# Start-up of the attention stage: earlier second-quarter key and query loads, a later load of the second batch's x, and finer waits on the first score slots

A Trainium2 kernel in raw Bass, reviewed for correctness before it was run.

## The reference

~~~python
import numpy as np
import jax
import jax.numpy as jnp
def _softmax(x, axis=-1):
    return jax.nn.softmax(x, axis=axis)
def _gelu(x):
    return jax.nn.gelu(x, approximate=True)
def _silu(x):
    return jax.nn.silu(x)
def _sigmoid(x):
    return jax.nn.sigmoid(x)
def _layernorm(x, axis=-1, eps=1e-05):
    m = jnp.mean(x, axis=axis, keepdims=True)
    v = jnp.var(x, axis=axis, keepdims=True)
    return (x - m) / jnp.sqrt(v + eps)
def _scatter_add(tgt, idx, src, axis=0):
    return tgt.at[idx].add(src)
def _segment_sum(src, seg, n):
    return jax.ops.segment_sum(src, seg, n)
kernel_name = 'mk_xattn_ffn_d1_seqx_r4_e2babb'
def setup_inputs(seed: int=0):
    np.random.seed(seed)
    _w = jnp.asarray
    def _rec_inputs():
        import jax
        import jax.numpy as jnp
        _rk = jax.random.key(seed)
        x = -0.0002928 + 1 * jax.random.normal(jax.random.fold_in(_rk, 1), (8, 512, 256), jnp.float32)
        _lenS = 512 - jax.random.randint(jax.random.fold_in(_rk, 7), (8,), 0, max(1, 512 // 4) + 1, jnp.int32)
        _lenS2 = 1601 - jax.random.randint(jax.random.fold_in(_rk, 8), (8,), 0, max(1, 1601 // 4) + 1, jnp.int32)
        _ctx_1024P = jax.random.normal(jax.random.fold_in(_rk, 11), (8, 16, 256), jnp.float32)
        _ctx_1024c = jax.random.dirichlet(jax.random.fold_in(_rk, 511), 0.3 * jnp.ones((16,), jnp.float32), (8, 1601))
        _ctx_1024t = jnp.einsum('bsk,bkd->bsd', _ctx_1024c, _ctx_1024P)
        _ctx_1024t = _ctx_1024t * jax.lax.rsqrt(jnp.mean(jnp.square(_ctx_1024t)) + 1e-12) * 0.953939
        ctx_1024 = -1.39393e-06 + 0.999914 * (_ctx_1024t + 0.3 * jax.random.normal(jax.random.fold_in(_rk, 611), (8, 1601, 256), jnp.float32))
        return (x, ctx_1024)
    x, ctx_1024 = _rec_inputs()
    def _L0_xattn_setup():
        import jax, jax.numpy as jnp
        import numpy as np
        EMBED_DIM = 256
        NUM_HEADS = 16
        HEAD_DIM = EMBED_DIM // NUM_HEADS
        key = jax.random.key(seed)
        ks = jax.random.split(key, 7)
        B, S, E = (2, 512, EMBED_DIM)
        bound = float(np.sqrt(6.0 / (E + E)))
        mkw = lambda k: jax.random.uniform(k, (E, E), jnp.float32, -bound, bound)
        return {'query': jax.random.normal(ks[0], (B, S, E), jnp.float32), 'key': jax.random.normal(ks[1], (B, S, E), jnp.float32), 'value': jax.random.normal(ks[2], (B, S, E), jnp.float32), 'Wq': mkw(ks[3]), 'Wk': mkw(ks[4]), 'Wv': mkw(ks[5]), 'Wo': mkw(ks[6])}
    _L0_xattn_all = _L0_xattn_setup()
    _L0_xattn_in = {k: v for k, v in _L0_xattn_all.items() if k in ('Wq', 'Wk', 'Wv', 'Wo')}
    del _L0_xattn_all
    def _L0_ffn_setup():
        import jax, jax.numpy as jnp
        import numpy as np
        B, S, D = (4, 1024, 256)
        E, F_EXP = (16, 512)
        F_C = 2.0
        F_SH = 512
        key = jax.random.key(seed)
        ks = jax.random.split(key, 8)
        s = 0.02
        return {'hidden_states': jax.random.normal(ks[0], (B, S, D), jnp.float32), 'gate_w': jax.random.normal(ks[1], (E, D), jnp.float32) * s, 'Wg': jax.random.normal(ks[2], (E, F_EXP, D), jnp.float32) * s, 'Wu': jax.random.normal(ks[3], (E, F_EXP, D), jnp.float32) * s, 'Wd': jax.random.normal(ks[4], (E, D, F_EXP), jnp.float32) * s, 'Ws_g': jax.random.normal(ks[5], (F_SH, D), jnp.float32) * s, 'Ws_u': jax.random.normal(ks[6], (F_SH, D), jnp.float32) * s, 'Ws_d': jax.random.normal(ks[7], (D, F_SH), jnp.float32) * s}
    _L0_ffn_all = _L0_ffn_setup()
    _L0_ffn_in = {k: v for k, v in _L0_ffn_all.items() if k in ('gate_w', 'Wg', 'Wu', 'Wd', 'Ws_g', 'Ws_u', 'Ws_d')}
    del _L0_ffn_all
    return {'x': x, 'ctx_1024': ctx_1024, 'L0_xattn_Wq': _L0_xattn_in['Wq'], 'L0_xattn_Wk': _L0_xattn_in['Wk'], 'L0_xattn_Wv': _L0_xattn_in['Wv'], 'L0_xattn_Wo': _L0_xattn_in['Wo'], 'L0_ffn_gate_w': _L0_ffn_in['gate_w'], 'L0_ffn_Wg': _L0_ffn_in['Wg'], 'L0_ffn_Wu': _L0_ffn_in['Wu'], 'L0_ffn_Wd': _L0_ffn_in['Wd'], 'L0_ffn_Ws_g': _L0_ffn_in['Ws_g'], 'L0_ffn_Ws_u': _L0_ffn_in['Ws_u'], 'L0_ffn_Ws_d': _L0_ffn_in['Ws_d']}
def reference(x, ctx_1024, L0_xattn_Wq, L0_xattn_Wk, L0_xattn_Wv, L0_xattn_Wo, L0_ffn_gate_w, L0_ffn_Wg, L0_ffn_Wu, L0_ffn_Wd, L0_ffn_Ws_g, L0_ffn_Ws_u, L0_ffn_Ws_d):
    import jax
    import jax.numpy as jnp
    def _L0_xattn_ref(query, key, value, Wq, Wk, Wv, Wo):
        import jax, jax.numpy as jnp
        import numpy as np
        EMBED_DIM = 256
        NUM_HEADS = 16
        HEAD_DIM = EMBED_DIM // NUM_HEADS
        B, L, E = query.shape
        H, D = (NUM_HEADS, HEAD_DIM)
        scale = D ** (-0.5)
        q = (query @ Wq.T).reshape(B, L, H, D) * scale
        k = (key @ Wk.T).reshape(B, -1, H, D)
        v = (value @ Wv.T).reshape(B, -1, H, D)
        scores = jax.nn.sigmoid(jnp.einsum('blhd,bshd->bhls', q, k))
        o = jnp.einsum('bhls,bshd->blhd', scores, v).reshape(B, L, E)
        return o @ Wo.T
    def _L0_ffn_ref(hidden_states, gate_w, Wg, Wu, Wd, Ws_g, Ws_u, Ws_d):
        import jax, jax.numpy as jnp
        import numpy as np
        B, S, D = (4, 1024, 256)
        E, F_EXP = (16, 512)
        F_C = 2.0
        F_SH = 512
        b, s, d = hidden_states.shape
        e = gate_w.shape[0]
        cap = int(s * F_C / e)
        logits = jnp.einsum('bsd,ed->bse', hidden_states, gate_w)
        scores = jax.nn.softmax(logits, axis=-1).transpose(0, 2, 1)
        topk_w, topk_idx = jax.lax.top_k(scores, cap)
        x_tok = jnp.take_along_axis(hidden_states[:, None, :, :], topk_idx[..., None], axis=2)
        g = jnp.einsum('becd,efd->becf', x_tok, Wg)
        u = jnp.einsum('becd,efd->becf', x_tok, Wu)
        h = jax.nn.gelu(g, approximate=False) * u
        eo = jnp.einsum('becf,edf->becd', h, Wd) * topk_w[..., None]
        offs = (jnp.arange(b) * s)[:, None, None]
        flat_idx = (topk_idx + offs).reshape(-1)
        flat = jnp.zeros((b * s, d), hidden_states.dtype)
        flat = flat.at[flat_idx].add(eo.reshape(-1, d))
        out = flat.reshape(b, s, d)
        gs = jnp.einsum('bsd,fd->bsf', hidden_states, Ws_g)
        us = jnp.einsum('bsd,fd->bsf', hidden_states, Ws_u)
        shared = jnp.einsum('bsf,df->bsd', jax.nn.gelu(gs, approximate=False) * us, Ws_d)
        return out + shared
    x = x + _L0_xattn_ref(_layernorm(x, axis=-1), ctx_1024, ctx_1024, L0_xattn_Wq, L0_xattn_Wk, L0_xattn_Wv, L0_xattn_Wo)
    x = x + _L0_ffn_ref(_layernorm(x, axis=-1), L0_ffn_gate_w, L0_ffn_Wg, L0_ffn_Wu, L0_ffn_Wd, L0_ffn_Ws_g, L0_ffn_Ws_u, L0_ffn_Ws_d)
    return x
_drawn_inputs = setup_inputs
def setup_inputs(seed=0):
    import zlib
    import numpy as np
    out = dict(_drawn_inputs(seed))
    spreads = {}
    factors = {'L0_ffn_gate_w': 35.734,
     'L0_ffn_Wg': 39.435,
     'L0_ffn_Wu': 32.223,
     'L0_ffn_Wd': 33.429,
     'L0_ffn_Ws_g': 21.642,
     'L0_ffn_Ws_u': 8.0,
     'L0_ffn_Ws_d': 8.0}
    for name, (base, spread) in spreads.items():
        noise = np.random.default_rng([zlib.crc32(name.encode()), seed]).standard_normal(out[name].shape)
        drawn = base * np.exp(spread * noise) if base else spread * noise
        out[name] = jnp.asarray(drawn.astype(out[name].dtype))
    for name, factor in factors.items():
        out[name] = (out[name] * factor).astype(out[name].dtype)
    return out
~~~

## The kernel before

This version passed the check below.

Parts that the change does not touch are left out, as marked.

~~~python
from contextlib import ExitStack
import concourse.bass as bass
from concourse import mybir
from concourse.alu_op_type import AluOpType as ALU
F32 = mybir.dt.float32
F32R = mybir.dt.float32r
I32 = mybir.dt.int32
U32 = mybir.dt.uint32
ACT = mybir.ActivationFunctionType
AX_X = mybir.AxisListType.X
P = 128
B, S, D = 8, 512, 256
T = 1601
TP = T + 1
H, HD = 16, 16
KC = D // P
TT = S // P
NST = -(-T // P)
CHUNK = 512
NCH = -(-TP // CHUNK)
SCALE = HD ** -0.5
QUARTERS = 4 * B
QPB = 4 * NST
QUADS = QPB * B
GROUPS = 2 * NST
RING = 5
KEY_RING = 3
KEY_PART = (0, 1, 0)
QUERY_PART = (0, 0, 1)
STACK = HD * len(KEY_PART)
ROWS = P // 2
STACK_DMAS = 16 * 2 * len(KEY_PART)
TURN = 32
BLOCKS = P // TURN
PLACE_DMAS = 16 * BLOCKS ** 2
DIRECT_ROWS = 2
E, F, CAP = 16, 512, 64
FT = F // P
SETS = E + 1
UNITS = B + E
EPS = 1e-5
WQ, WK, WV, WO = range(4)
def key_rows(st):
    return min(P, T - P * st)
def chunk_of(kc):
    s0 = CHUNK * kc
    return s0, min(CHUNK, TP - s0), range(s0 // P, min(NST, (s0 + CHUNK) // P))
def quad_of(n):
    quarter, st = divmod(n, NST)
    return quarter // 4, quarter // 2 % 2, quarter % 2, st
BEFORE = [("T", 0, 0), ("T", 0, 1), ("K", 0, 0, 0), ("Q", 0, 0), ("V", 0, 0, 0), ("V", 0, 0, 1),
          ("K", 0, 1, 0), ("K", 0, 0, 1), ("V", 0, 1, 0), ("V", 0, 1, 1), ("K", 0, 1, 1)]
FIRST = BEFORE[:4]
BANK_AFTER = {("V", 0, 1, 0): ("T", 0, 0), ("V", 0, 1, 1): ("T", 0, 1), ("K", 0, 1, 1): ("K", 0, 1, 0)}
BY_ACT = [task for task in BEFORE if task[0] != "V"]
# ... lines 56 to 75 left out
OPENING = ("SSTSSWSSTWSSTSWSSTSWSSTSWSSSWWSSWSTTSSSWWSSTSWSSTSWSSSWWWSSTSWSSSWWSTSTSSWSSWSTSTSSWWSSSWW"
           "STSTSSWWSSSWWSTSWSSSWWSTSWSSTSWSSTSWSSTSWSSTSWSSTSWSSSWWSTTSTSWSSSWWSSSWWSSTSWSSSWWSSSWWSS")
EACH = ("SSWWSSTSWSSSWWSTSTSSWWSSTSSWSSSWWSSTSSWSSSWWSSTSWSSSWWSTSTSSWWSSSWWSSSWWSSTSWSSTSWSSSWWSTS"
        "WSSSWWSSSWWSTSWSSTSWSSTSWSSSWTWSSTSWSSTSWSSTSWSSSWWSTTSSWSTSWSSSWWSSSWWSSTSWSSSWWSSSWWSS")
CLOSING = ("SSSWWSSSWWSSTSSWSSSWWSSTSSWSSWSSWSSWSSWSWSSWSSWSSWSSWSSWSSWSSWSWSSWSSWSSWSWSSWSSWSSWSWSSWS"
           "SWSSWTSSWSSWSSWSSWSWSSWSSWSSWSSWSSWSSWSSWSSWSSWSSWSSWSSWSSWSSWSSWSSWSSWW")
def steps():
    out, pair, tile = [], 0, 0
    for b in range(B):
        mine, products = [], iter(beside(b))
        for what in (OPENING if b == 0 else EACH if b + 1 < B else CLOSING):
            if what == "S":
                mine.append(("S", pair))
                pair += 1
            elif what == "W":
                mine.append(("W", tile))
                tile += 1
            else:
                mine.append(("T", next(products)))
        assert next(products, None) is None
        out.append(mine)
    assert pair == 2 * QUADS and tile == QUADS
    return out
STEPS = steps()
ORDER = BEFORE + [which for b in range(B) for what, which in STEPS[b] if what == "T"]
AFTER = [("O", B - 1, 0), ("O", B - 1, 1), ("N", B - 1, 0), ("N", B - 1, 1), ("G", B - 1)]
ORDER += AFTER
COUNT = {task: i + 1 for i, task in enumerate(ORDER)}
KEY_ORDER = [task for task in ORDER if task[0] == "K"]
DIRECT = [("K", 0, 0, kc) for kc in range(NCH)]
WRITTEN = [task for task in KEY_ORDER if task not in DIRECT]
SLOTS = 3
FIRST_SLOT = 1
IN_RING = [which for b in range(B) for _, which in
           [s for s in STEPS[b] if s[0] == "S" or (s[0] == "T" and s[1][0] != "G")]]
SLOT = {x: (i + FIRST_SLOT) % SLOTS for i, x in enumerate(IN_RING)}
LEFT = {x: IN_RING[i - SLOTS] if i >= SLOTS else BEFORE[-1] for i, x in enumerate(IN_RING)}
HALVED = [task for task in IN_RING if not isinstance(task, int) and task[0] in "KQ"]
LAST_OF = {(b, kc): [t for t in ORDER if (t[0] == "K" and t[1::2] == (b, kc)) or t[:3] == ("V", b, kc)][-1]
           for b in range(B) for kc in range(NCH)}
def keys_loaded(quarter):
    slot = quarter % KEY_RING
    return STACK_DMAS * sum(q % KEY_RING == slot for q in range(1, quarter + 1))
def parts_written(buf, i):
    return 16 * len(WRITTEN[:i][buf::2])
def split_of(i):
    return i + 1 if i < 2 else 2 * i
class Count:
    def __init__(self):
        self.n = 0
    def up(self):
        self.n += 1
        return 1
    def now(self):
        return self.n
def piece(n, i):
    if n + 1 < UNITS:
        return i, slice(0, S)
    return i % FT, slice(S // 2 * (i // FT), S // 2 * (i // FT + 1))
def wait_past(engine, sem, value):
    if value > 0:
        engine.wait_ge(sem, value)
def build(nc, x, ctx_t, w_attn, gate_t, w_gu, w_d, out):
    with ExitStack() as keep:
        def sem(name):
            return keep.enter_context(nc.semaphore(name))
        def dram(name, shape, dt):
            return nc.dram_tensor(name, shape, dt, kind="Internal").ap()
        def sbuf(stack):
            return lambda name, shape, dt=F32: stack.enter_context(nc.sbuf_tensor(name, shape, dt))
        key_scr = [[dram(f"key_scr{p}{g}", (2, P, TP), F32) for g in range(2)] for p in range(2)]
        query_scr = [[dram(f"query_scr{p}{g}", (2, P, S), F32) for g in range(2)] for p in range(2)]
        resid_scr = dram("resid_scr", (B, P, TT, D), F32)
# ... lines 149 to 193 left out
        with ExitStack() as stage_a:
            sa = sbuf(stage_a)
            ctx_raw = [sa(f"ctx_raw{i}", [P, KC, CHUNK]) for i in range(2)]
            ctx_hi = sa("ctx_hi", [P, KC, CHUNK], F32R)
            ctx_lo = sa("ctx_lo", [P, KC, CHUNK], F32R)
            key_parts = [sa(f"key_parts{i}", [P, 2, CHUNK], F32R) for i in range(2)]
            query_parts = [sa(f"query_parts{i}", [P, 2, S], F32R) for i in range(2)]
            values = [sa("values0", [P, NST, 2, 4, 2 * HD])]
            values.append(sa("values1", [P, NST, 2, 4, 2 * HD]))
            keys = [sa(f"keys{i}", [P, 2, TP + 2], F32R) for i in range(KEY_RING)]
            queries = [sa(f"queries{i}", [P, 2, 2, S], F32R) for i in range(2)]
            with ExitStack() as early_stage:
                ctx_next = [sbuf(early_stage)(f"ctx_next{i}", [P, KC, CHUNK], F32R) for i in range(2)]
            probs = sa("probs", [P, RING, 4, S])
            ctx_tail = [sa(f"ctx_tail{i}", [P, KC, TP - CHUNK * (NCH - 1)], F32R) for i in range(2)]
            gate_out = sa("gate_out", [P, P])
            whole = sa("whole", [P, S])
# ... lines 211 to 241 left out
        score = [keep.enter_context(nc.psum_tensor(f"score{i}", [P, 2, S], F32)) for i in range(3)]
        acc = keep.enter_context(nc.psum_tensor("acc", [P, S], F32))
        misc = keep.enter_context(nc.psum_tensor("misc", [P, S], F32))
        sums_bank = [acc, misc]
        first_bank = dict(zip(BEFORE, (score[0][:, 0, :], score[0][:, 1, :], score[1][:, 0, :], score[2][:, 0, :],
                                       score[1][:, 1, :], score[2][:, 1, :], misc[:], acc[:],
                                       score[0][:, 0, :], score[0][:, 1, :], misc[:])))
# ... lines 249 to 258 left out
        gate_in = sem("gate_in")
        w_split = sem("w_split")
        gates_in = sem("gates_in")
        w_first_hi = sem("w_first_hi")
        w_late_lo = sem("w_late_lo")
        ctx_first_hi = sem("ctx_first_hi")
        ln_first = sem("ln_first")
        first_hi = sem("first_hi")
        first_queries_in = sem("first_queries_in")
        first_copies_in = sem("first_copies_in")
        mask_step = sem("mask_step")
        ctx_in = [sem(f"ctx_in{i}") for i in range(2)]
        ctx_split = sem("ctx_split")
        x_in = sem("x_in")
        x_again_in = sem("x_again_in")
        ln_step = sem("ln_step")
        xn_ready = sem("xn_ready")
        norm_ready = sem("norm_ready")
        norm_turned = sem("norm_turned")
        norm_placed = sem("norm_placed")
        norm_split = sem("norm_split")
        split_step = sem("split_step")
        misc_full = sem("misc_full")
        misc_copied = sem("misc_copied")
        direct_written = sem("direct_written")
        key_written = [sem(f"key_written{i}") for i in range(2)]
        first_keys_in = [sem(f"first_keys_in{i}") for i in range(NCH)]
        keys_in = [sem(f"keys_in{i}") for i in range(KEY_RING)]
        query_written = [sem(f"query_written{i}") for i in range(2)]
        queries_in = [sem(f"queries_in{i}") for i in range(2)]
        scores_done = sem("scores_done")
        probs_done = sem("probs_done")
        quad_done = sem("quad_done")
        acc_copied = sem("acc_copied")
        halves_added = sem("halves_added")
        o_split = sem("o_split")
        post_stored = sem("post_stored")
        nt_stored = sem("nt_stored")
        set_in = [sem(f"set_in{i}") for i in range(2)]
        set_hi = sem("set_hi")
        set_split = sem("set_split")
        tok_in = [sem(f"tok_in{i}") for i in range(2)]
        resid_read = [sem(f"resid_read{i}") for i in range(2)]
        g_full = sem("g_full")
        u_full = sem("u_full")
        gelu_done = sem("gelu_done")
        hidden_done = sem("hidden_done")
        hid_hi_done = sem("hid_hi_done")
        hid_split = sem("hid_split")
        d_full = sem("d_full")
        d_copied = sem("d_copied")
        scaled = sem("scaled")
        tok_full = sem("tok_full")
        tok_copied = sem("tok_copied")
        turned = sem("turned")
# ... lines 314 to 323 left out
        SHARED_OUT = 16 * (B // 2)
        W2 = (w_hi, w_lo)
        PRODUCTS = ((0, 0), (0, 1), (1, 0))
        FIRST_PRODUCTS = ((0, 0), (1, 0), (0, 1))
        STORE = 32
# ... lines 329 to 331 left out
        def _(sp):
# ... lines 333 to 341 left out
            def write_keys(task):
# ... lines 343 to 346 left out
                if task in DIRECT:
                    sp.dma_start(to, direct_parts[kc][:, :, 0:n].bitcast(F32)).then_inc(direct_written, 16)
                    return
                buf = WRITTEN.index(task) % 2
                sp.dma_start(to, key_parts[buf][:, :, 0:n].bitcast(F32)).then_inc(key_written[buf], 16)
            def keys_written(task):
                if task in DIRECT:
                    sp.wait_ge(direct_written, 16 * len(DIRECT))
                    return
                done = WRITTEN.index(task) + 1
                for buf in range(2):
                    wait_past(sp, key_written[buf], parts_written(buf, done))
            def read_keys(quarter, s0, n, arrived):
                b, half, e, _ = quad_of(NST * quarter)
                for j, part in enumerate(KEY_PART):
                    for g in range(2):
                        sp.dma_start(
                            keys[quarter % KEY_RING][stack_rows(j, g), :, s0:s0 + n].bitcast(F32),
                            key_scr[b % 2][half][part, scratch_rows(e, g), s0:s0 + n]
                            .rearrange("(r h) s -> r h s", r=HD)).then_inc(arrived, 16)
            def stack_keys(quarter):
                b, half, _, _ = quad_of(NST * quarter)
                keys_written(("K", b, half, NCH - 1))
                wait_past(sp, scores_done, GROUPS * (quarter - KEY_RING + 1))
                read_keys(quarter, 0, TP, keys_in[quarter % KEY_RING])
            def write_queries(b, half):
                sp.wait_ge(misc_copied, COUNT["Q", b, half])
                sp.dma_start(query_scr[b % 2][half].rearrange("j p s -> p j s"),
                             query_parts[half][:].bitcast(F32)).then_inc(query_written[half], 16)
            def stack_queries(b, half):
                sp.wait_ge(query_written[half], 16 * (b + half))
                wait_past(sp, scores_done, GROUPS * (4 * (b - 1) + 2 * half + 2))
                for j, part in enumerate(QUERY_PART):
                    for g in range(2):
                        for e in range(2):
# ... lines 382 to 385 left out
            def load_resid_a(b):
                if b:
                    sp.wait_ge(post_stored, STORE * b)
                else:
                    sp.wait_ge(direct_written, 16 * len(DIRECT))
                    sp.wait_ge(first_keys_in[2], STACK_DMAS)
                sp.dma_start(resid[:], x_rows[b]).then_inc(x_again_in, 16)
            def load_x(b):
                sp.wait_ge(misc_copied, COUNT["T", b - 1, KC - 1])
                sp.dma_start(xn[:], x_rows[b]).then_inc(x_in, 16)
# ... lines 396 to 400 left out
            def store_norm_t(b):
                if b + 1 < B:
                    sp.wait_ge(norm_split, b + 1)
                else:
                    sp.wait_ge(misc_copied, COUNT["N", b, KC - 1])
                for part, tile in enumerate((nt_hi, nt_lo)):
                    sp.dma_start(norm_t_scr[part][b], tile[:].bitcast(F32)).then_inc(nt_stored, 16)
            def place_gates(b):
# ... lines 409 to 412 left out
                                 ).then_inc(gates_in, 16)
            def place_keys(kc, parts=(0, 1)):
                s0, n, _ = chunk_of(kc)
                for j, part in enumerate(KEY_PART):
                    for g in range(2 if part in parts else 0):
                        sp.dma_start(
                            keys[0][stack_rows(j, g), :, s0:s0 + n].bitcast(F32),
                            direct_parts[kc][scratch_rows(0, g), part, 0:n].bitcast(F32)
                            ).then_inc(first_keys_in[kc], 16)
            def first_keys(kc):
                task = ("K", 0, 0, kc)
                if task in BEFORE:
                    sp.wait_ge(first_hi, BY_ACT.index(task) + 1)
                    place_keys(kc, (0,))
                    sp.wait_ge(misc_copied, COUNT[task])
                    place_keys(kc, (1,))
                else:
                    sp.wait_ge(misc_copied, COUNT[task])
                    place_keys(kc)
            def second_queries():
                sp.wait_ge(misc_copied, COUNT["Q", 0, 0])
                for j, part in enumerate(QUERY_PART):
                    for g in range(2):
                        sp.dma_start(queries[0][stack_rows(j, g), 1, :, :].bitcast(F32),
                                     query_parts[0][scratch_rows(1, g), part, :].bitcast(F32)
                                     ).then_inc(queries_in[0], 16)
            first_keys(0)
            write_keys(("K", 0, 1, 0))
            first_keys(1)
            write_keys(("K", 0, 1, 1))
            for kc in range(2):
                write_keys(("K", 0, 0, kc))
            load_x(1)
            for b in range(B):
                for what, which in STEPS[b]:
                    if what == "S" and which == 2 * QPB // 2:
                        load_resid_a(0)
                    if what == "S" and b:
                        q = which % (2 * QPB) / 2
                        if q == 0:
                            stack_queries(b, 1)
                            stack_keys(4 * b + 2)
                        if q == NST:
                            store_norm(b - 1)
                            stack_keys(4 * b + 3)
                        if q == 24:
                            store_norm_t(b - 1)
                            load_resid_a(b)
                    if what == "T":
                        task = which
                        if task[:3] == ("K", 0, 0):
                            first_keys(task[3])
                            write_keys(task)
                            if task[3] == NCH - 1:
                                second_queries()
                                stack_keys(1)
                        elif task[0] == "K":
                            write_keys(task)
                            if task == ("K", 0, 1, NCH - 1):
                                stack_keys(2)
                        elif task[0] == "Q":
                            write_queries(*task[1:])
                            if task[1] and task[2] == 0:
                                stack_queries(task[1], 0)
                        elif task[0] == "T" and task[2] == KC - 1 and task[1] + 1 < B:
                            load_x(task[1] + 1)
                        elif task == ("G", b - 1):
                            place_gates(b - 1)
                        if task == ("Q", 0, 1):
                            stack_queries(0, 1)
                        if task == ("V", 1, 0, 1):
                            stack_keys(3)
                        if task == ("K", b + 1, 1, NCH - 1):
                            stack_keys(4 * b + 4)
                            stack_keys(4 * b + 5)
            def load_weights(s, slot):
                sp.dma_start(gu_raw[slot][:].rearrange("p w k f -> p (w k) f"),
                             w_gu[s].rearrange("w (k p) f -> p (w k) f", p=P)
                             ).then_inc(set_in[slot], 16)
                sp.dma_start(d_raw[slot][:], w_d[s].rearrange("(t p) d -> p t d", p=P)
                             ).then_inc(set_in[slot], 16)
            def load_tokens(b):
                for part, tile in enumerate((tok_hi, tok_lo)):
                    sp.dma_start(tile[b % 2][:].bitcast(F32), norm_t_scr[part][b]).then_inc(tok_in[b % 2], 16)
            def load_resid(b):
                sp.dma_start(resid_in[b % 2][:], resid_scr[b]).then_inc(resid_read[b % 2], 16)
            sp.wait_ge(misc_copied, COUNT["V", B - 1, NCH - 1, 0])
            keys_written(KEY_ORDER[-1])
            for half in range(2):
                sp.wait_ge(query_written[half], 16 * (B - 1 + half))
# ... lines 503 to 769 left out
        def _(dve):
# ... lines 771 to 854 left out
            def query_chunk(task):
# ... lines 856 to 861 left out
                if (b, half) == (1, 0):
                    dve.wait_ge(first_queries_in, STACK_DMAS - 32)
                    dve.wait_ge(first_copies_in, 32)
                    dve.wait_ge(queries_in[0], STACK_DMAS)
                else:
                    wait_past(dve, query_written[half], 16 * (b - 1 + half))
# ... lines 868 to 892 left out
            def norm_apply(to, of, ready):
                dve.wait_ge(ln_step, ln.now())
                if to is norm:
                    dve.wait_ge(first_keys_in[1], STACK_DMAS)
                for t in range(TT):
                    last = dve.tensor_scalar(to[:, t, :], of[:, t, :], mv[:, t, 0:1], rs[:, t:t + 1],
                                             ALU.subtract, ALU.mult)
                last.then_inc(ready, 1)
            def first_sums(b):
                dve.wait_ge(x_in, 16 * (b + 1))
                norm_sums(xn)
            def acc_out(quarter):
                _, half, e, _ = quad_of(NST * quarter)
                bank = sums_bank[quarter % 2]
                dve.wait_ge(quad_done, NST * (quarter + 1))
                if e == 0:
                    wait_past(dve, o_split, quarter // 2)
                    dve.tensor_scalar(o_sum[:], bank[:], mine[:, 0:1], None, ALU.mult
                                      ).then_inc(acc_copied, 1)
                    return
                dve.wait_ge(acc_copied, quarter)
                dve.scalar_tensor_tensor(out=o_sum[:], in0=bank[:], scalar=mine[:, 1:2], in1=o_sum[:],
                                         op0=ALU.mult, op1=ALU.add).then_inc(acc_copied, 1)
                dve.wait_ge(acc_copied, quarter + 1)
                if quarter == 1:
                    dve.wait_ge(direct_written, 16 * len(DIRECT))
                    dve.wait_ge(first_keys_in[0], STACK_DMAS)
                    dve.wait_ge(first_keys_in[NCH - 1], STACK_DMAS)
                dve.tensor_copy(o_hi[:, half, :], o_sum[:]).then_inc(split_step, s.up())
                dve.wait_ge(split_step, s.now())
# ... lines 923 to 1267 left out
        def _(pe):
            ROW_TILES = [slice(ROWS * e, ROWS * (e + 1)) for e in range(2)]
# ... lines 1270 to 1280 left out
            def value_product(task, bank):
# ... lines 1282 to 1284 left out
                for i, st in enumerate(tiles[2 * two:2 * two + 2]):
                    n, s0 = key_rows(st), P * (st - tiles[0])
                    for j, (a, c) in enumerate(PRODUCTS):
                        for k in range(KC):
                            for e, rows in enumerate(ROW_TILES):
                                mm = pe.matmul(bank[0:n, e, D * i:D * (i + 1)],
                                               parts_of_ctx(b, kc)[a][rows, k, s0:s0 + n], W2[c][rows, WV, k, :],
                                               start=(j == 0 and k == 0), stop=(j == 2 and k == KC - 1))
                return mm
            def query_halves(half, bank):
                for j, (a, c) in enumerate(PRODUCTS):
                    for k in range(KC):
                        for e, rows in enumerate(ROW_TILES):
                            mm = pe.matmul(bank[:, e, :], W2[a][rows, WQ, k, P * half:P * (half + 1)],
                                           (nt_hi, nt_lo)[c][rows, k, :],
                                           start=(j == 0 and k == 0), stop=(j == 2 and k == KC - 1))
                return mm
            def turned_halves(tile, k, bank):
                for t in range(TT):
                    for e, rows in enumerate(ROW_TILES):
                        mm = pe.transpose(bank[:, e, ROWS * t:ROWS * (t + 1)], tile[rows, t, P * k:P * (k + 1)],
                                          ident[rows, rows])
                return mm
            def out_halves(b, t2, bank):
                pe.wait_ge(o_split, 2 * (b + 1))
                for t in range(2 * t2, 2 * t2 + 2):
                    for j, (a, c) in enumerate(PRODUCTS):
                        for g in range(2):
                            for e, rows in enumerate(ROW_TILES):
                                mm = pe.matmul(bank[:, e, D * (t % 2):D * (t % 2 + 1)],
                                               (o_hi, o_lo)[a][rows, g, P * t:P * (t + 1)], W2[c][rows, WO, g, :],
# ... lines 1316 to 1321 left out
            def out_product(b, t2):
                pe.wait_ge(o_split, 2 * (b + 1))
                for t in range(2 * t2, 2 * t2 + 2):
                    for j, (a, c) in enumerate(PRODUCTS):
                        for g in range(2):
                            mm = pe.matmul(misc[:, D * (t % 2):D * (t % 2 + 1)],
# ... lines 1328 to 1330 left out
            def gate_product(b):
# ... lines 1332 to 1334 left out
                else:
                    of = [(k, part[:, k, :].bitcast(F32).rearrange("p (t i q) -> p t i q", i=BLOCKS, q=TURN))
                          for part in (nt_hi, nt_lo) for k in range(KC)]
                for i, (k, tokens) in enumerate(of):
                    for t in range(TT):
                        mm = pe.matmul(misc[TURN * t:TURN * (t + 1), 0:P], gate[:, k, :], tokens[:, t, :, :],
                                       start=(i == 0), stop=(i == len(of) - 1))
                return mm
            def wait_slot(which):
                left = LEFT[which]
                if isinstance(left, int):
                    pe.wait_ge(probs_done, left + 1)
# ... lines 1347 to 1350 left out
            def whole_keys(task, bank):
                _, b, half, kc = task
                _, n, _ = chunk_of(kc)
                pe.wait_ge(ctx_split, split_of(NCH * b + kc))
                for j, (a, c) in enumerate(PRODUCTS):
                    for k in range(KC):
                        mm = pe.matmul(bank[:, 0:n], W2[a][:, WK, k, P * half:P * (half + 1)],
# ... lines 1358 to 1360 left out
            def whole_values(task, bank):
                _, b, kc, two = task
                pe.wait_ge(ctx_split, split_of(NCH * b + kc))
                tiles = chunk_of(kc)[2]
                for i, st in enumerate(tiles[2 * two:2 * two + 2]):
                    s0 = P * (st - tiles[0])
                    for j, (a, c) in enumerate(PRODUCTS):
                        for k in range(KC):
                            mm = pe.matmul(bank[:, D * i:D * (i + 1)], parts_of_ctx(b, kc)[a][:, k, s0:s0 + P],
# ... lines 1370 to 1377 left out
            def product(task):
                kind, b = task[:2]
                if task in FIRST:
                    pe.wait_ge(xn_ready, b + 1)
                    transposed(xn, task[2], first_bank[task]).then_inc(misc_full, 1)
                    return
                if task in IN_RING:
                    wait_slot(task)
                    bank = score[SLOT[task]]
# ... lines 1387 to 1395 left out
                elif kind == "O" and b + 1 < B:
                    if b == 0 and task[2] == 0:
                        pe.wait_ge(w_split, 3)
                        pe.wait_ge(gate_in, 16)
                    mm = out_halves(b, task[2], bank)
                elif kind == "O":
                    if task[2]:
                        pe.wait_ge(misc_copied, COUNT[task] - 1)
                    mm = out_product(b, task[2])
                elif kind == "N":
                    pe.wait_ge(misc_copied, COUNT[task] - 1)
                    pe.wait_ge(norm_ready, b + 1)
                    mm = transposed(norm, task[2], misc)
                else:
                    if b + 1 < B:
                        pe.wait_ge(acc_copied, 4 * (b + 1) + 2)
                    else:
                        pe.wait_ge(misc_copied, COUNT[task] - 1)
                    mm = gate_product(b)
                mm.then_inc(misc_full, 1)
            def scores(k):
                n, pair = divmod(k, 2)
                b, half, e, st = quad_of(n)
                quarter, rows = n // NST, key_rows(st)
                if pair == 0:
                    if quarter == 0 and st % (CHUNK // P) == 0:
                        pe.wait_ge(first_keys_in[P * st // CHUNK], STACK_DMAS)
                    if quarter and st == 0:
                        pe.wait_ge(keys_in[quarter % KEY_RING], keys_loaded(quarter))
                    if st == 0 and (e == 0 or quarter == 1):
                        wait_queries(b, half, e)
                wait_slot(k)
                for g in range(2):
                    of = slice(ROWS * g, ROWS * g + STACK)
                    mm = pe.matmul(score[SLOT[k]][0:rows, g, :],
                                   keys[quarter % KEY_RING][of, pair, P * st:P * st + rows],
                                   queries[half][of, e, pair, :], start=True, stop=True)
                mm.then_inc(scores_done, 1)
            def wait_queries(b, half, e):
                if (b, half, e) == (0, 0, 0):
                    pe.wait_ge(first_queries_in, STACK_DMAS - 32)
                    pe.wait_ge(first_copies_in, 32)
                elif half == 0:
                    pe.wait_ge(queries_in[0], 2 * STACK_DMAS * b + STACK_DMAS)
                else:
                    pe.wait_ge(queries_in[1], 2 * STACK_DMAS * (b + 1))
            def weighted_sum(n):
                b, half, e, st = quad_of(n)
                rows = key_rows(st)
                pe.wait_ge(probs_done, 2 * n + 2)
                if st == 0:
                    wait_past(pe, acc_copied, n // NST - 1)
                    if n // NST < 2:
                        pe.wait_ge(misc_copied, len(BEFORE))
                    if n // NST % 4 == 3 and b:
                        pe.wait_ge(misc_copied, COUNT["G", b - 1])
                if n < NST and st % 2 == 0:
                    pe.wait_ge(misc_copied, COUNT["V", 0, P * st // CHUNK, st // 2 % 2])
                if n % QPB == 0 and n:
                    pe.wait_ge(misc_copied, COUNT["V", b, NCH - 1, 0])
                for c in range(4):
                    mm = pe.matmul(sums_bank[n // NST % 2][32 * c:32 * (c + 1), :], values[b % 2][0:rows, st, half, c, :],
                                   probs[0:rows, (n + 1) % RING, c, :], start=(st == 0), stop=(st == NST - 1))
                mm.then_inc(quad_done, 1)
            def first_part(bank, w, of, j):
# ... lines 1461 to 1466 left out
            pe.wait_ge(const_ready, IDENTITY)
            for _ in range(EARLY):
                pe.matmul(misc[:, 0:P], ident[:], ident[:], start=True, stop=True)
            pe.wait_ge(w_first_hi, 1)
# ... lines 1471 to 1487 left out
            pe.wait_ge(w_late_lo, 2)
            for task in BEFORE[len(FIRST):]:
                early_product(task)
            for b in range(B):
# ... lines 1492 to 1499 left out
            def up(n, par, slot, quarters):
                for f in quarters:
                    of, cols = piece(n, f)
                    for w, bank, full in ((0, g_bank, g_full), (1, u_bank, u_full)):
                        wait_past(pe, (gelu_done, hidden_done)[w], FT * n + f - 1)
                        for j, (a, b) in enumerate(PRODUCTS):
                            for k in range(KC):
                                mm = pe.matmul(bank[:, f % 2, cols],
# ... lines 1508 to 1512 left out
            def down(n, par, slot):
                pe.wait_ge(hid_split, FT * (n + 1))
                for t2 in range(2):
# ... lines 1516 to 1519 left out
                    for t in range(2 * t2, 2 * t2 + 2):
                        for j, (a, b) in enumerate(PRODUCTS):
                            for f in range(FT):
                                mm = pe.matmul(d_bank[:, t2, D * (t % 2):D * (t % 2 + 1)],
# ... lines 1524 to 1527 left out
            def last_down(n, par, slot, t):
                pe.wait_ge(scaled, 2 * (n - B))
                for f in range(FT):
                    pe.wait_ge(hid_split, FT * n + FT * (t // 2) + (FT - 1 if f + 1 < FT else FT))
                    for j, (a, b) in enumerate(PRODUCTS):
                        mm = pe.matmul(last_bank[t], (hid_hi, hid_lo)[a][par][:, f, P * t:P * (t + 1)],
                                       (d_hi, d_lo)[b][slot][:, f, :],
# ... lines 1535 to 1558 left out
            for n in range(2, B):
# ... lines 1560 to 1576 left out
                if n == 6:
                    pe.wait_ge(soft_step, CHOICE_DONE)
                    for i, table in enumerate((top_row, top_w)):
                        pe.transpose(t_bank[i][:, 0:P], table[:].rearrange("p i c -> p (i c)"),
                                     ident[:]).then_inc(tok_full, tf.up())
                    assert tf.n == TABLES
                if n == B - 1:
                    pe.wait_ge(tok_copied, TABLES)
                    transpose_rows(0, 0)
                up(n, par, 0, (2, 3))
            def expert(e, par):
                n, slot = e + B, 1 - par
                pe.wait_ge(set_split, 2 * e + 3)
                if e < DIRECT_ROWS:
                    pe.wait_ge(tok_copied, TABLES + KC * e + KC)
                else:
                    pe.wait_ge(tok_split, e + 1 - DIRECT_ROWS)
                up(n, par, slot, (0, 1))
                if e + 1 < DIRECT_ROWS:
                    transpose_rows(e + 1, 1 - par)
                pe.wait_ge(set_split, 2 * e + 2)
                down(n - 1, 1 - par, 1 - slot)
                up(n, par, slot, (2, 3))
            for e in range(E):
                expert(e, e % 2)
            up(UNITS - 1, 1, 0, (4, 5))
            pe.wait_ge(set_split, 2 * SETS)
            last_down(UNITS - 1, 1, 0, 0)
            up(UNITS - 1, 1, 0, (6, 7))
            for t in range(1, TT):
                last_down(UNITS - 1, 1, 0, t)
IDENTITY = 4
EARLY = 20
SOFT_SUB = 2
SOFT_DONE = SOFT_SUB + E // 4 - 1 + 4
CHOICE_DONE = SOFT_DONE + 3 * (CAP // 8) + 3
TABLES = 4
def kernel(x, ctx_1024, L0_xattn_Wq, L0_xattn_Wk, L0_xattn_Wv, L0_xattn_Wo, L0_ffn_gate_w,
           L0_ffn_Wg, L0_ffn_Wu, L0_ffn_Wd, L0_ffn_Ws_g, L0_ffn_Ws_u, L0_ffn_Ws_d):
    import numpy as np
    import concourse.bacc as bacc
    from concourse.bass_utils import run_bass_kernel_spmd
    f32 = np.float32
    ctx_t = np.zeros((B, D, TP), f32)
    ctx_t[:, :, :T] = np.asarray(ctx_1024).transpose(0, 2, 1)
    gate_up = [np.stack([np.asarray(g).T, np.asarray(u).T]) for g, u in
               [(L0_ffn_Ws_g, L0_ffn_Ws_u)] + [(L0_ffn_Wg[e], L0_ffn_Wu[e]) for e in range(E)]]
    downs = [np.asarray(d).T for d in [L0_ffn_Ws_d] + [L0_ffn_Wd[e] for e in range(E)]]
    by_tile = lambda w: np.asarray(w).reshape(2, 2, 2, 2, HD, D).transpose(0, 3, 2, 4, 1, 5).reshape(D, D)
    arrays = {
        "x": np.asarray(x).reshape(B * S, D),
        "ctx_t": ctx_t,
        "w_attn": np.stack([w.T for w in (by_tile(L0_xattn_Wq), by_tile(L0_xattn_Wk),
                                    np.asarray(L0_xattn_Wv), np.asarray(L0_xattn_Wo))]),
        "gate_t": np.asarray(L0_ffn_gate_w).T,
        "w_gu": np.stack(gate_up),
        "w_d": np.stack(downs),
    }
    arrays = {k: np.ascontiguousarray(v) for k, v in arrays.items()}
    nc = bacc.Bacc("TRN2", target_bir_lowering=False, num_devices=1)
    args = [nc.dram_tensor(k, v.shape, mybir.dt.from_np(v.dtype), kind="ExternalInput").ap()
            for k, v in arrays.items()]
    out = nc.dram_tensor("out", (B * S, D), F32, kind="ExternalOutput").ap()
# ... lines 1640 to 1643 left out
~~~

## The change

The change shortens the opening of the attention pipeline. Quarter 1's stacked keys are fetched in two pieces: the first `AHEAD` = 1024 columns as soon as key chunks 0 and 1 are in `key_scr`, with their own semaphore `second_keys_in`, and the rest after the last chunk. The second query load moves ahead of the scratch stores, and the load of the next batch's x moves behind the urgent traffic. The first three users of the score ring now wait only for the early product that last held their slot, and the PE warm-up shrinks from 20 to 16 matmuls.

~~~diff
--- before.py
+++ after.py
@@ -102,15 +102,17 @@
 ORDER += AFTER
 COUNT = {task: i + 1 for i, task in enumerate(ORDER)}
 KEY_ORDER = [task for task in ORDER if task[0] == "K"]
 DIRECT = [("K", 0, 0, kc) for kc in range(NCH)]
+AHEAD = 2 * CHUNK
 WRITTEN = [task for task in KEY_ORDER if task not in DIRECT]
 SLOTS = 3
 FIRST_SLOT = 1
 IN_RING = [which for b in range(B) for _, which in
            [s for s in STEPS[b] if s[0] == "S" or (s[0] == "T" and s[1][0] != "G")]]
 SLOT = {x: (i + FIRST_SLOT) % SLOTS for i, x in enumerate(IN_RING)}
-LEFT = {x: IN_RING[i - SLOTS] if i >= SLOTS else BEFORE[-1] for i, x in enumerate(IN_RING)}
+LEFT = {x: IN_RING[i - SLOTS] for i, x in enumerate(IN_RING) if i >= SLOTS}
+LEFT.update(zip(IN_RING, (("V", 0, 0, 0), ("V", 0, 0, 1), ("V", 0, 1, 1))))
 HALVED = [task for task in IN_RING if not isinstance(task, int) and task[0] in "KQ"]
 LAST_OF = {(b, kc): [t for t in ORDER if (t[0] == "K" and t[1::2] == (b, kc)) or t[:3] == ("V", b, kc)][-1]
            for b in range(B) for kc in range(NCH)}
 def keys_loaded(quarter):
@@ -282,8 +284,9 @@
         misc_copied = sem("misc_copied")
         direct_written = sem("direct_written")
         key_written = [sem(f"key_written{i}") for i in range(2)]
         first_keys_in = [sem(f"first_keys_in{i}") for i in range(NCH)]
+        second_keys_in = sem("second_keys_in")
         keys_in = [sem(f"keys_in{i}") for i in range(KEY_RING)]
         query_written = [sem(f"query_written{i}") for i in range(2)]
         queries_in = [sem(f"queries_in{i}") for i in range(2)]
         scores_done = sem("scores_done")
@@ -436,14 +439,14 @@
                         sp.dma_start(queries[0][stack_rows(j, g), 1, :, :].bitcast(F32),
                                      query_parts[0][scratch_rows(1, g), part, :].bitcast(F32)
                                      ).then_inc(queries_in[0], 16)
             first_keys(0)
+            second_queries()
             write_keys(("K", 0, 1, 0))
             first_keys(1)
             write_keys(("K", 0, 1, 1))
             for kc in range(2):
                 write_keys(("K", 0, 0, kc))
-            load_x(1)
             for b in range(B):
                 for what, which in STEPS[b]:
                     if what == "S" and which == 2 * QPB // 2:
                         load_resid_a(0)
@@ -462,11 +465,15 @@
                         task = which
                         if task[:3] == ("K", 0, 0):
                             first_keys(task[3])
                             write_keys(task)
+                            if task[3] == 2:
+                                sp.wait_ge(direct_written, 32)
+                                read_keys(1, 0, AHEAD, second_keys_in)
                             if task[3] == NCH - 1:
-                                second_queries()
-                                stack_keys(1)
+                                load_x(1)
+                                keys_written(task)
+                                read_keys(1, AHEAD, TP - AHEAD, keys_in[1])
                         elif task[0] == "K":
                             write_keys(task)
                             if task == ("K", 0, 1, NCH - 1):
                                 stack_keys(2)
@@ -1419,9 +1426,11 @@
                 quarter, rows = n // NST, key_rows(st)
                 if pair == 0:
                     if quarter == 0 and st % (CHUNK // P) == 0:
                         pe.wait_ge(first_keys_in[P * st // CHUNK], STACK_DMAS)
-                    if quarter and st == 0:
+                    if quarter == 1 and st == 0:
+                        pe.wait_ge(second_keys_in, STACK_DMAS)
+                    if quarter and st == (AHEAD // P if quarter == 1 else 0):
                         pe.wait_ge(keys_in[quarter % KEY_RING], keys_loaded(quarter))
                     if st == 0 and (e == 0 or quarter == 1):
                         wait_queries(b, half, e)
                 wait_slot(k)
@@ -1605,9 +1614,9 @@
             up(UNITS - 1, 1, 0, (6, 7))
             for t in range(1, TT):
                 last_down(UNITS - 1, 1, 0, t)
 IDENTITY = 4
-EARLY = 20
+EARLY = 16
 SOFT_SUB = 2
 SOFT_DONE = SOFT_SUB + E // 4 - 1 + 4
 CHOICE_DONE = SOFT_DONE + 3 * (CAP // 8) + 3
 TABLES = 4
~~~

## The check

The check is the build for the chip, then a run in the instruction-level simulator with its race detector on. The run must end, and the outputs must be finite and agree with the reference within bounds. The ways it can end:

A. it passes
B. a data race: two accesses to the same memory (SBUF, PSUM or DRAM) that nothing orders, a PSUM bank conflict among them
C. a semaphore race: a wait that different increments can meet, or an increment or clear that is not ordered with a wait and can change what the wait sees
D. deadlock or hang: instructions wait on each other for ever, whether the build finds the cycle, the simulator stops, or the run times out
E. NaN or inf turns up in an output or on the way
F. wrong values: finite, but they differ from the reference by more than the check allows
G. a read of memory that was never written or still holds another tile's data, or an access out of bounds
H. the build refuses the kernel: no space, an operand or instruction that the hardware rules do not allow, or a check of the builder such as low-precision accumulation
I. the chip stops the program with an error

## The review, before the run

**Sizes.** `NCH` = 4, `NST` = 13, `STACK_DMAS` = 96, `len(DIRECT)` = 4, `GROUPS` = 26. `AHEAD` = 1024 covers key chunks 0 and 1 exactly, so key tiles 0 to 7.

**The early key read: least trust.** Four stores share `direct_written`, each adding 16: `("K", 0, 0, 0)` to `("K", 0, 0, 3)`. SP issues the stores of chunks 0 and 1 in its prologue. At task `("K", 0, 0, 2)` it runs `first_keys(2)`, then `write_keys(task)`, and only then `sp.wait_ge(direct_written, 32)`. Three stores, worth up to 48, have been issued by that wait. It means "chunks 0 and 1 have landed", but 16 from chunk 0 and 16 from chunk 2 also make 32. So do partial counts of all three.

The DMA page of the Trainium skill says a copy's 16 increments come from engines that finish independently. It also says completion is not FIFO per issuing engine, and that a later DMA sharing the semaphore can fill an earlier one's count.

Something else could still force stores 0 and 1 to finish before store 2 is issued. `first_keys(2)` waits only on `misc_copied`, and each chunk has its own `direct_parts[kc]`, so the copy of chunk 2 has no evident need to wait for an earlier store. Every other wait shown on `direct_written` asks for the full 64, where no ambiguity exists.

`key_written` is different. There are two semaphores, one per staging buffer, and reuse of a buffer should keep one store in flight on each. `direct_written` shows no such protection. The following `read_keys(1, 0, AHEAD, second_keys_in)` reads `key_scr[0][0]` columns 0 to 1023, so an early pass of the wait also reads unfinished DRAM. Waiting before `write_keys(task)`, or giving the first two stores their own semaphore, would close this.

**Second part of quarter 1.** `keys_written(task)` for chunk 3 waits for 64, which is the total. Safe.

**Counts for the new loads.** Each `read_keys` issues 6 DMAs, or 96. `second_keys_in` gets 96 and PE waits for 96 at st 0. `keys_in[1]` gets 96 and `keys_loaded(1)` is 96, awaited at st 8, whose first column is 1024. Quarter 4 then expects 192. Safe.

**Score slots.** `IN_RING[0..2]` take slots 1, 2 and 0.
- Slot 1 held `("K",0,0,0)` and `("V",0,0,0)`, slot 2 held Q and `("V",0,0,1)`, and slot 0 last held `("V",0,1,0)` and `("V",0,1,1)`.
- The new `LEFT` entries name the last occupant of each slot.
- `weighted_sum` still waits `misc_copied, len(BEFORE)` before `acc` or `misc` is reused.

**`probs` over `ctx_next`.** The early stage is closed before `probs` is allocated, so the two may overlap. PE issues all `BEFORE` matmuls ahead of the first score matmul, whose `scores_done` releases the first `probs` write. PE completes in order. Safe.

**Query move.** `second_queries()` keeps its wait on `COUNT["Q", 0, 0]`, and it still adds 96 to `queries_in[0]`. DVE still waits for that before reusing `query_parts[0]`.

**`load_x(1)`.** It now follows the wait for the copy of `("K",0,0,3)`. If DVE reached `first_sums(1)` before that copy, SP and DVE would block each other. The call site is left out, so this stays a smaller doubt. Overwriting `xn` later is otherwise harmless.

**Rest.** `EARLY` = 16 only shortens warm-up matmuls into `misc`. No arithmetic, dtype or shape changes. Column slices stay within `TP`.

Chances: A 9%, B 9%, C 70%, D 8%, E 0.5%, F 1%, G 1.5%, H 0.5%, I 0.5%.

Forecast: C.

## The result

The version failed with a semaphore race.

~~~text
SemaphoreRace: SP (I-99) waits for semaphore $130 direct_written >= 32, which can be met by SP (I-86) (incremented it to 16), SP (I-88) (incremented it to 32) and also by SP (I-88) (incremented it to 32), SP (I-97) (incremented it to 48): on hardware the wait may pass after either.
~~~

## The repair

A later version passed the same check. Against the failing version:

~~~diff
--- before.py
+++ after.py
@@ -459,22 +459,22 @@
                             store_norm(b - 1)
                             stack_keys(4 * b + 3)
                         if q == 24:
                             store_norm_t(b - 1)
                             load_resid_a(b)
                     if what == "T":
                         task = which
                         if task[:3] == ("K", 0, 0):
                             first_keys(task[3])
-                            write_keys(task)
                             if task[3] == 2:
                                 sp.wait_ge(direct_written, 32)
                                 read_keys(1, 0, AHEAD, second_keys_in)
+                            write_keys(task)
                             if task[3] == NCH - 1:
                                 load_x(1)
                                 keys_written(task)
                                 read_keys(1, AHEAD, TP - AHEAD, keys_in[1])
                         elif task[0] == "K":
                             write_keys(task)
                             if task == ("K", 0, 1, NCH - 1):
                                 stack_keys(2)
                         elif task[0] == "Q":
~~~

## Which parts matter

Each of these was run through the same check:

- only the part of the repair at lines 468 to 468 (from `write_keys(task)`) of the failing version: deadlocked ("DeadlockException: Deadlock detected! / simulate(): machine quiescent with 41 timeline(s) still parked — deadlock: /   core 0 I-113: parked on SemWait { wait: SyncWait { sync_type: semaphore, id: 130, ant_name: Some("direct_written"), wait_mode: sem_ge_imm, wait_value: Some(64), wait_reg: None }, receive_overhead_ns: 0 }")
- only the part of the repair at lines 472 to 472 (from `if task[3] == NCH - 1:`) of the failing version: failed with a semaphore race, as before

## Why

**The fault.** SP issues four stores into `key_scr` that share one semaphore, `direct_written`. Each adds 16. In SP's code order:

1. The prologue loop `for kc in range(2): write_keys(("K", 0, 0, kc))` issues the stores of chunks 0 and 1. These are the first two increments, so the message's I-86 and I-88.
2. At task `("K", 0, 0, 2)`, `write_keys(task)` issues the store of chunk 2. This is the third increment, I-97.
3. `sp.wait_ge(direct_written, 32)` follows, I-99.

The wait is meant to say "chunks 0 and 1 are in DRAM". When SP reaches it, three stores worth 48 have been issued, and the wait asks for 32 of the 48. Chunks 0 and 1 make 32. Chunks 1 and 2 also make 32, with chunk 0 still in flight. These are the two pairs in the tool's message: I-86 with I-88, and I-88 with I-97.

Nothing shown makes the earlier stores finish before chunk 2's is issued. `first_keys(2)` waits only for `misc_copied`, and each chunk has its own `direct_parts[kc]`.

The next line, `read_keys(1, 0, AHEAD, second_keys_in)`, reads columns 0 to 1023 of `key_scr`, which are chunks 0 and 1. A wait that passes on the wrong pair lets that read run before its data is there.

**The repair.** It moves `write_keys(task)` from above the `task[3] == 2` block to below it. SP executes in order, so chunk 2's store is now issued only after the wait has passed. At the wait only two stores exist, worth 32 together. The wait asks for all of them, so only one set of increments can meet it. This is a cure: it makes the wait mean what the read needs. In code order, the price is that chunk 2's store is issued after the wait and the six reads.

Chunk 3 needs no change. `keys_written(task)` waits for `16 * len(DIRECT)` = 64, the total of all four stores, and still stands after chunk 3's own `write_keys(task)`.

**What the partial runs decide.**

- Only taking out the old call ends in deadlock. The ring loop then never stores chunks 2 and 3, so `direct_written` stops at 32. The parked instruction I-113 waits for 64. In code order the only increments left are the two prologue stores, both ahead of any wait for 64. No instruction holds it up; the increments are missing. The semaphore race is no longer what the run reports.
- Only adding the new call fails with the race as before. Chunk 2 is then stored twice, and the first store still precedes the wait.

So removing the call above the wait removes the race, and adding it below restores the count to 64. Both are needed.

**Nothing to do with it.** The repair leaves alone `second_keys_in`, the `LEFT` entries, the earlier `second_queries()`, the later `load_x(1)` and `EARLY = 16`. The repaired version passes with all of them.

**Not settled.** The deadlock message does not name I-113's engine. The listing shows waits for 64 in `keys_written`, in `load_resid_a` and in `acc_out`. No run shows whether the early read ever returned unfinished data. A separate semaphore for the first two stores should also serve (not run).

## On a chip

It could do harm on a chip. The Trainium skill's page "DMA: Bandwidth & Descriptors" states that when two DMAs in flight share a semaphore, the later one's early completions can fill the count before the earlier one has landed, and that stale data was seen this way on trn2. Here that could put unfinished key columns into `keys[1]` and so wrong scores into quarter 1; how often the timing would allow it is not shown (not run).

## The review in hindsight

The review named the cause and chose the right letter. The deciding step was to count stores issued ahead of the wait rather than stores the wait was meant for: "Three stores, worth up to 48, have been issued by that wait." It then looked for anything that would force the first two to finish earlier. It found that `first_keys(2)` waits only on `misc_copied` and that each chunk has its own `direct_parts[kc]`.

The contrast with the waits for 64 on the same semaphore was sound, since those ask for the full total. The suggested fix, "Waiting before `write_keys(task)`", is the repair.

One small difference: the review paired chunk 0 with chunk 2, while the tool's second set is chunk 1 with chunk 2. Both rest on the same arithmetic.

The doubt about `load_x(1)` came to nothing. The repair leaves that call where it was, and the repaired version passes.

## What to carry to other kernels

When a change adds a wait for part of what a shared DMA semaphore will receive, list every DMA on that semaphore that can be issued, from any engine, before the wait passes. If their sum exceeds the awaited value, the wait by itself does not say which of them landed. Place the wait before the next DMA on that semaphore is issued, as the repair did. When such a call is moved, check that the later waits for the full total still get every increment: dropping it alone deadlocked.
